# A change to a kernel

A Trainium2 kernel in raw Bass. Each change is traced through the code before it is run; then its result is given, and at the end why.

## The inputs

From the reference program:

~~~python
kernel_name = 'mk_recurrent_d2_jaxref_r8_d492d1'
~~~

The reference program's inputs, by name, type and shape:

~~~text
L0_attn_x: float32 [16, 256, 128]
L0_attn_A: float32 [64, 64]
L0_attn_Bw: float32 [64, 128]
L0_attn_Bb: float32 [64]
L0_attn_Cw: float32 [128, 64]
L0_attn_Cb: float32 [128]
L0_attn_Dw: float32 [128, 128]
L0_attn_Db: float32 [128]
L0_attn_W_ih: float32 [384, 128]
L0_attn_b_ih: float32 [384]
L0_attn_W_hh: float32 [384, 128]
L0_attn_b_hh: float32 [384]
L0_attn_proj_w: float32 [128, 128]
L0_attn_proj_b: float32 [128]
L0_attn_gate_w: float32 [2, 128]
L0_attn_gate_b: float32 [2]
L0_ffn_Wr: float32 [128, 8]
L0_ffn_W1: float32 [8, 128, 512]
L0_ffn_b1: float32 [8, 512]
L0_ffn_W2: float32 [8, 512, 128]
L0_ffn_b2: float32 [8, 128]
L1_attn_wq: float32 [1024, 128]
L1_attn_bq: float32 [1024]
L1_attn_wk: float32 [1024, 128]
L1_attn_bk: float32 [1024]
L1_attn_wv: float32 [1024, 128]
L1_attn_bv: float32 [1024]
L1_attn_wo: float32 [128, 1024]
L1_attn_bo: float32 [128]
L1_ffn_router_w: float32 [160, 128]
L1_ffn_expert_bias: float32 [160]
L1_ffn_w_gate: float32 [160, 64, 128]
L1_ffn_w_down: float32 [160, 128, 64]
L1_ffn_w_gate_shared: float32 [64, 128]
L1_ffn_w_down_shared: float32 [128, 64]
~~~

## The kernel

This version passes the check below. Parts that the changes do not touch are left out, as marked.

~~~python
from contextlib import ExitStack
import numpy as np
import concourse.bass as bass
from concourse import mybir
ALU = mybir.AluOpType
ACT = mybir.ActivationFunctionType
F32 = mybir.dt.float32
BF16 = mybir.dt.bfloat16
I32 = mybir.dt.int32
F32R = mybir.dt.float32r
U8 = mybir.dt.uint8
AX_X = mybir.AxisListType.X
P = 128
B, T = 16, 256
NTOK = B * T
NT = NTOK // P
NG = NTOK // 512
E0, F0 = 8, 512
FC = F0 // P
CAP0 = int(NTOK * 1.25 / E0)
SLOTS0 = 2 * CAP0 * E0
UNITS0 = 2 * CAP0 // 256
STEPS_MOE = UNITS0 * E0 * 4
STEPS_BEFORE = 40
STEPS_RESIDENT = 0
EPS = 1e-5
HEADS, HD = 16, 64
PAIRS = HEADS // 2
E1, TOPK1, F1 = 160, 8, 64
SLOT_TILES = -(-(NTOK * TOPK1 // P + E1 // 2) // 8) * 8
SLOTS = SLOT_TILES * P
NBODY = SLOT_TILES // 8
HB = B // 2
class Count:
    def __init__(self, sem):
        self.sem, self.n = sem, 0
    def raised_by(self, ins):
        self.n += 1
        ins.then_inc(self.sem, 1)
        return self.n
def build(nc, x, gin_w, half_w, misc_w, cols, rows, b2, w1, b1, w2,
          attn_w, attn_cols, attn_rows, router, router_row, w_gate, w_down, shared_gate, shared_down,
          jcols, sel_w, iotas, out):
    with ExitStack() as ctx:
        def sb(name, shape, dt=F32):
            return ctx.enter_context(nc.sbuf_tensor(name, shape, dt))
        def bank(name):
            return ctx.enter_context(nc.psum_tensor(name, [P, 512], F32))
        def sem(name):
            return ctx.enter_context(nc.semaphore(name))
# ... lines 51 to 66 left out
        def sb(name, shape, dt=F32, stack=layer0):
            return stack.enter_context(nc.sbuf_tensor(name, shape, dt))
# ... lines 69 to 83 left out
        slots0_xT = sb("slots0_xT", [P, 256])
        slots0_y = sb("slots0_y", [P, 2, P])
        second = sb("second", [P, NT, P])
        slot_to = sb("slot_to", [P, NT, 2], I32)
# ... lines 88 to 96 left out
        zg = sb("zg", [P, 16])
        omz = sb("omz", [P, 16])
        newn = sb("newn", [P, 16])
        scr = hist_g[:, :, :].rearrange("p b t -> p (b t)")
        scr2 = hist_s[:, :, :].rearrange("p b t -> p (b t)")
        layer0.close()
        def sb(name, shape, dt=F32):
            return ctx.enter_context(nc.sbuf_tensor(name, shape, dt))
        def under(name, before, shape, dt):
            with ExitStack() as stack:
                if before:
                    stack.enter_context(nc.sbuf_tensor(name + "_before", [P, before], F32))
                return stack.enter_context(nc.sbuf_tensor(name, shape, dt))
        w_high1 = under("w_high1", NTOK, [P, 2 * HEADS * HD], F32R)
        gate1 = sb("gate1", [P, E1 * F1])
        down_stack = ExitStack()
        down1 = down_stack.enter_context(nc.sbuf_tensor("down1", [P, E1 // 2, P], F32))
        down_stack.close()
        comb = sb("comb", [P, NT, E1])
        place = sb("place", [P, NT, E1])
        w_high0 = under("w_high0", NTOK // 2, [P, 2 * HEADS * HD], F32R)
        att = sb("att", [P, NT, P])
        chosen = att[:, :, :].rearrange("p n d -> p (n d)")[:, 0:NT * E1 // 2].bitcast(BF16) \
            .rearrange("p (n e) -> p n e", e=E1)
        att_flat = att[:, :, :].rearrange("p n d -> p (n d)")
        w_qk_high = [w_high0[:, :], w_high1[:, :]]
        hsT = gate1[:, 0:NTOK]
        w_low = under("w_low", 0, [P, 2 * HEADS * HD], F32R)
        aw = sb("aw", [P, 4, HEADS * HD])
        acols = sb("acols", [P, 2, PAIRS])
        arows = sb("arows", [P, HEADS * HD + P])
        sg_w = sb("sg_w", [P, F1])
        sd_w = sb("sd_w", [F1, P])
        place8 = sb("place8", [P, NT, TOPK1])
        slot = sb("slot", [P, NT, TOPK1], I32)
        w8 = sb("w8", [P, NT, TOPK1])
        top8 = sb("top8", [P, NT, TOPK1])
        pair_row = sb("pair_row", [1, 4 * P], U8)
        edge = sb("edge", [P, SLOT_TILES])
        iota = sb("iota", [P, P + E1 // 2])
        slot_iota, pair_iota = iota[:, 0:P], iota[:, P:P + E1 // 2]
        jcol = sb("jcol", [P, 4])
        tile_e = sb("tile_e", [P, 4])
        tile_edge = sb("tile_edge", [P, 4])
        tile_u8 = sb("tile_u8", [P, 4], U8)
        rows_g = sb("rows_g", [P, 16, P])
        small = rows_g[:, :, :].rearrange("p n d -> p (n d)")
        rT = small[:, 0:E1]
        cnt_f, cnt_inc, cnt_even, first_odd = (small[:, E1 + E1 // 2 * k:E1 + E1 // 2 * (k + 1)] for k in range(4))
        sel_f = small[:, E1:E1 + 63]
        cnt_i = small[:, 3 * E1:3 * E1 + E1 // 2].bitcast(I32)
        rrow, offs = small[0:1, 4 * E1:5 * E1], small[:, 5 * E1:6 * E1]
        junk = small[:, 6 * E1:8 * E1].rearrange("p (k e) -> p k e", e=E1)
        par_row = small[:, 8 * E1:8 * E1 + 4 * P]
        bias_b = par_row[0:65, 0:E1 // 2].bitcast(BF16)
        bf = small[:, 8 * E1 + 4 * P:].bitcast(BF16)
        upper_b, ones_b, sel_b, tile_tot = bf[:, 0:P], bf[:, P:2 * P], bf[:, 2 * P:2 * P + 63], bf[0:NT, 320:320 + E1]
        attn_stack = ExitStack()
        def sb(name, shape, dt=F32, stack=attn_stack):
            return stack.enter_context(nc.sbuf_tensor(name, shape, dt))
        xb = sb("xb", [P, 2 * P])
        xr = sb("xr", [P, 2, T], F32R)
        qT = sb("qT", [P, 2, 2, T], F32R)
        kT = sb("kT", [P, 2, 2, T], F32R)
        v_sb = sb("v_sb", [P, 2, 2, P])
        probs = sb("probs", [P, 2, 2, T])
        probsT = sb("probsT", [P, 2, 2, T])
        negmax = sb("negmax", [P, 2, 2])
        sums = sb("sums", [P, 4, 2, 2])
        rsums = sb("rsums", [P, 2, 2])
        ctx_sb = sb("ctx_sb", [P, 2, P])
        ctxT = sb("ctxT", [P, 2 * P])
        attn_stack.close()
        def sb(name, shape, dt=F32):
            return ctx.enter_context(nc.sbuf_tensor(name, shape, dt))
        slots_x = sb("slots_x", [P, 2, 512])
        slots_xT = sb("slots_xT", [P, 2, 512])
        hid = sb("hid", [P, 2, 512])
        hidT = sb("hidT", [P, 2, 512])
        own = rows_g[:, 8:16, :].rearrange("p (h s) d -> p h (s d)", h=2)
        slots_y = sb("slots_y", [P, 2, 512])
        ps_rec = [bank("ps_rec0"), bank("ps_rec1")]
        ps_up = [bank("ps_up0"), bank("ps_up1")]
        ps_y = ctx.enter_context(nc.psum_tensor("ps_y", [P, 2, 512], F32))
        ps_t = [bank("ps_t0"), bank("ps_t1")]
        ps_r, ps_n, ps_zv, ps_rows = ps_rec[0], ps_rec[1], ps_t[0], ps_t[1]
        ps_qk, ps_v, ps_s, ps_ctx, ps_o = ps_rec[0], ps_rec[1], ps_up, ps_t[0], ps_t[1]
        x_loaded = [sem(f"x_loaded{c}") for c in range(4)]
        consts_loaded = sem("consts_loaded")
        w1_loaded = [sem("w1_loaded0"), sem("w1_loaded1")]
        w2_loaded = [sem("w2_loaded0"), sem("w2_loaded1")]
        dve_done = sem("dve_done")
        centred = sem("centred")
        squared = sem("squared")
        var_ready = sem("var_ready")
        std_ready = sem("std_ready")
        xn_ready = sem("xn_ready")
        turned = sem("turned")
        xnT_ready = sem("xnT_ready")
        gin_mm = sem("gin_mm")
        gin_act = sem("gin_act")
        gin_dve = sem("gin_dve")
        biases_ready = sem("biases_ready")
        bias_rows = sem("bias_rows")
        zeros_ready = sem("zeros_ready")
        logits_ready = sem("logits_ready")
        shifted = sem("shifted")
        exps_ready = sem("exps_ready")
        onehot_ready = sem("onehot_ready")
        ranks_ready = sem("ranks_ready")
        slots0_ready = sem("slots0_ready")
        zeroed0 = sem("zeroed0")
        first_scaled = sem("first_scaled")
        scattered0 = [sem("scattered0_even"), sem("scattered0_odd")]
        gathered0 = [sem("rows0_gathered_even"), sem("rows0_gathered_odd")]
        rnn_ready = sem("rnn_ready")
        ssm_ready = sem("ssm_ready")
        r_done = sem("r_done")
        n_done = sem("n_done")
        zv_done = sem("zv_done")
        thr_ready = sem("thr_ready")
        thzv_ready = sem("thzv_ready")
        sumn_ready = sem("sumn_ready")
        cand_ready = sem("cand_ready")
        x0_in = sem("x0_in")
        x0_turned = sem("x0_turned")
        x0T_ready = sem("x0T_ready")
        y0_out = sem("y0_out")
        y0_stored = sem("y0_stored")
        up_ready = sem("up_ready")
        gelu_ready = sem("gelu_ready")
        down_done = sem("down_done")
        dve_step = sem("dve_step")
        silu_th = sem("silu_th")
        acc_final = sem("acc_final")
        y_ready = sem("y_ready")
        y_scaled = sem("y_scaled")
        y_used = sem("y_used")
        x1_ready = sem("x1_ready")
        stored = sem("stored")
        table_ready = sem("table_ready")
        attn_loaded = sem("attn_loaded")
        experts_loaded = sem("experts_loaded")
        probs1_mm = sem("probs1_mm")
        probs1_ready = sem("probs1_ready")
        chosen_ready = sem("chosen_ready")
        counts_mm = sem("counts_mm")
        tot_ready = sem("tot_ready")
        place_mm = sem("place_mm")
        place_ready = sem("place_ready")
        slots_ready = sem("slots_ready")
        scattered = [sem("scattered_even"), sem("scattered_odd")]
        zeroed = sem("zeroed")
        table_stored = sem("table_stored")
        table_loaded = sem("table_loaded")
        bias_split = sem("bias_split")
        top_found = sem("top_found")
        marked = sem("marked")
        place_read = sem("place_read")
        xb_ready = sem("xb_ready")
        wq_scaled = sem("wq_scaled")
        w_split = sem("w_split")
        xr_high = sem("xr_high")
        xr_ready = sem("xr_ready")
        qk_high = sem("qk_high")
        q_mm = sem("q_mm")
        qk_ready = sem("qk_ready")
        v_mm = sem("v_mm")
        v_ready = sem("v_ready")
        scores_done = sem("scores_done")
        max_ready = sem("max_ready")
        exp_done = sem("exp_done")
        tr_done = sem("tr_done")
        pt_copied = [sem("pt_copied0"), sem("pt_copied1")]
        pv_done = sem("pv_done")
        normed = sem("normed")
        ctxt_done = sem("ctxt_done")
        ctxT_ready = sem("ctxT_ready")
        out_done = sem("out_done")
        o_evicted = sem("o_evicted")
        weights_done = sem("weights_done")
        acc1_used = sem("acc1_used")
        own_ready = sem("own_ready")
        shared_mm = sem("shared_mm")
        shared_ready = sem("shared_ready")
        shared_y = sem("shared_y")
        y1_ready = sem("y1_ready")
        y1_silu = sem("y1_silu")
        y1_done = sem("y1_done")
        gathered = [sem(f"gathered{i}") for i in range(16)]
        x_in, x_turned, xT_ready, up1_done, silu1_done, h_turned, hT_ready, down1_done, y_out, y_stored = (
            [sem(f"{name}{h}") for h in range(2)] for name in
            ("x_in", "x_turned", "xT_ready", "up1_done", "silu1_done", "h_turned", "hT_ready",
             "down1_done", "y_out", "y_stored"))
        recip_done = sem("recip_done")
        xs_dram = nc.dram_tensor("xs_dram", (SLOTS, P), F32, kind="Internal").ap()
        ys_dram = nc.dram_tensor("ys_dram", (SLOTS, P), F32, kind="Internal").ap()
        xs0_dram = nc.dram_tensor("xs0_dram", (SLOTS0 + 2 * NTOK, P), F32, kind="Internal").ap()
        ys0_dram = nc.dram_tensor("ys0_dram", (SLOTS0 + P, P), F32, kind="Internal").ap()
        pair_dram = nc.dram_tensor("pair_dram", (4 * P,), U8, kind="Internal").ap()
        par_dram = nc.dram_tensor("par_dram", (4 * P,), F32, kind="Internal").ap()
        block = ctx.enter_context(nc.Block())
        @block.sync
        def _(sp):
            xd = x.rearrange("(n p) d -> p n d", p=P)
            for c in range(4):
                sp.dma_start(x_tok[:, 8 * c:8 * c + 8, :], xd[:, 8 * c:8 * c + 8, :]).then_inc(x_loaded[c], 16)
            sp.wait_ge(zeros_ready, 1)
            with sp.Fori(0, SLOTS0 // 1024) as i:
                sp.dma_start(xs0_dram[bass.ds(i * 1024, 1024), :].rearrange("(p r) d -> p (r d)", p=P), zeros[:, :]) \
                    .then_inc(zeroed0, 16)
            sp.dma_start(ys0_dram[SLOTS0:, :], zeros[:, 0:P]).then_inc(zeroed0, 16)
            with sp.Fori(0, SLOTS // 1024) as i:
                sp.dma_start(xs_dram[bass.ds(i * 1024, 1024), :].rearrange("(p r) d -> p (r d)", p=P), zeros[:, :]) \
                    .then_inc(zeroed, 16)
            def load_unit(g):
                sp.dma_start(slots0_x[:, :, :], xs0_dram[bass.ds(g * 256, 256), :].rearrange("(s p) d -> p s d", p=P)) \
                    .then_inc(x0_in, 16)
            for k in range(2):
                sp.wait_ge(scattered0[k], 16 * NT)
            load_unit(0)
            sp.sem_inc(y0_stored, 16)
            with sp.Fori(0, UNITS0 * E0) as g:
                sp.wait_ge(x0_turned, g + 1)
                load_unit((g + 1) % (UNITS0 * E0))
                sp.wait_ge(y0_out, g + 2)
                sp.dma_start(ys0_dram[bass.ds(g * 256, 256), :].rearrange("(s p) d -> p s d", p=P),
                             slots0_y[:, :, :]).then_inc(y0_stored, 16)
            sp.wait_ge(x1_ready, NG)
            sp.wait_ge(x0_in, 16 * (UNITS0 * E0 + 1))
            for dst, src in ((rT, router), (rrow, router_row), (sg_w[:, :], shared_gate),
                             (sd_w[:, :], shared_down), (aw[:, :, :], attn_w.rearrange("p (k n) -> p k n", k=4)),
                             (acols[:, :, :], attn_cols.rearrange("p (k n) -> p k n", k=2)),
                             (arows[:, :], attn_rows.partition_broadcast(P)), (jcol[:, :], jcols),
                             (sel_f, sel_w), (iota[:, :], iotas)):
                sp.dma_start(dst, src).then_inc(attn_loaded, 16)
            sp.dma_start(gate1[:, :], w_gate).then_inc(experts_loaded, 16)
            sp.wait_ge(table_ready, 2)
            sp.dma_start(pair_dram.rearrange("(p c) -> p c", p=P), tile_u8[:, :]).then_inc(table_stored, 16)
            sp.dma_start(par_dram.rearrange("(p c) -> p c", p=P), tile_edge[:, :]).then_inc(table_stored, 16)
            sp.wait_ge(table_stored, 32)
            sp.dma_start(pair_row[:, :], pair_dram.rearrange("(a n) -> a n", a=1)).then_inc(table_loaded, 16)
            sp.dma_start(par_row, par_dram.partition_broadcast(P)).then_inc(table_loaded, 16)
            sp.wait_ge(weights_done, 2 * 128)
            sp.dma_start(down1[:, :, :], w_down.rearrange("p (k n) -> p k n", n=P)).then_inc(experts_loaded, 16)
            def load_slots(it, h):
                sp.dma_start(slots_x[:, h, :].rearrange("p (s d) -> p s d", d=P),
                             xs_dram[bass.ds(it * 1024 + h * 512, 512), :].rearrange("(s p) d -> p s d", p=P)) \
                    .then_inc(x_in[h], 16)
            for k in range(2):
                sp.wait_ge(scattered[k], 16 * NT * TOPK1 // 2)
            sp.wait_ge(o_evicted, HB)
            for h in range(2):
                load_slots(0, h)
                sp.wait_ge(x_turned[h], 1)
                load_slots(1, h)
                sp.sem_inc(y_stored[h], 16)
            with sp.Fori(0, NBODY) as it:
                for h in range(2):
                    sp.wait_ge(x_turned[h], it + 2)
                    load_slots((it + 2) % NBODY, h)
                for h in range(2):
                    sp.wait_ge(y_out[h], it + 2)
                    sp.dma_start(ys_dram[bass.ds(it * 1024 + h * 512, 512), :].rearrange("(s p) d -> p s d", p=P),
                                 slots_y[:, h, :].rearrange("p (s d) -> p s d", d=P)).then_inc(y_stored[h], 16)
            outd = out.rearrange("(n p) d -> p n d", p=P)
            for g in range(NG):
                sp.wait_ge(y1_done, g + 1)
                sp.dma_start(outd[:, 4 * g:4 * g + 4, :], x_tok[:, 4 * g:4 * g + 4, :]).then_inc(stored, 16)
            sp.wait_ge(stored, 16 * NG)
            sp.wait_ge(zeroed, 16 * (SLOTS // 1024))
            for h in range(2):
                sp.wait_ge(x_in[h], 16 * (NBODY + 2))
                sp.wait_ge(y_stored[h], 16 * (NBODY + 1))
        @block.gpsimd
        def _(pool):
            nc.gpsimd.memset(zeros[:, :], 0.0).then_inc(zeros_ready, 1)
            def load_expert(e):
                pool.dma_start(w1_sb[:, e % 2, :], w1[e]).then_inc(w1_loaded[e % 2], 16)
                pool.dma_start(w2_sb[:, e % 2, :, :], w2[e].rearrange("(c p) d -> p c d", p=P)) \
                    .then_inc(w2_loaded[e % 2], 16)
            load_expert(0)
            load_expert(1)
            pool.wait_ge(slots0_ready, 1)
            pool.wait_ge(zeroed0, 16 * (SLOTS0 // 1024 + 1))
            pool.wait_ge(rnn_ready, STEPS_RESIDENT + 1)
            for n in range(NT):
                for k in range(2):
                    if n:
                        pool.wait_ge(scattered0[k], 16 * n)
                    nc.gpsimd.indirect_dma_start(xs0_dram, bass.IndirectOffsetOnAxis(ap=slot_to[:, n, k:k + 1], axis=0),
                                                 xn_tok[:, n, :], None).then_inc(scattered0[k], 16)
            for e in range(2, E0):
                pool.wait_ge(down_done, 4 * UNITS0 * (e - 1))
                load_expert(e)
            for k in range(2):
                pool.wait_ge(scattered0[k], 16 * NT)
            pool.wait_ge(y0_stored, 16 * (UNITS0 * E0 + 1))
            pool.wait_ge(rnn_ready, STEPS_BEFORE + STEPS_MOE + STEPS_RESIDENT + 1)
            for n in range(NT):
                for k, dst in enumerate((xn_tok, second)):
                    if n:
                        pool.wait_ge(gathered0[k], 16 * n)
                    nc.gpsimd.indirect_dma_start(dst[:, n, :], None, ys0_dram,
                                                 bass.IndirectOffsetOnAxis(ap=slot_from[:, n, k:k + 1], axis=0)) \
                        .then_inc(gathered0[k], 16)
            pool.wait_ge(slots_ready, 1)
            pool.wait_ge(zeroed, 16 * (SLOTS // 1024))
            for n in range(NT):
                for k in range(TOPK1):
                    if n or k >= 2:
                        pool.wait_ge(scattered[k % 2], 16 * (n * (TOPK1 // 2) + k // 2))
                    nc.gpsimd.indirect_dma_start(xs_dram, bass.IndirectOffsetOnAxis(ap=slot[:, n, k:k + 1], axis=0),
                                                 xn_tok[:, n, :], None).then_inc(scattered[k % 2], 16)
            for h in range(2):
                pool.wait_ge(y_stored[h], 16 * (NBODY + 1))
            for i in range(NT * TOPK1):
                if i >= 16:
                    pool.wait_ge(acc1_used, i - 15)
                if i >= 2:
                    pool.wait_ge(gathered[(i - 2) % 16], 16 * ((i - 2) // 16 + 1))
                nc.gpsimd.indirect_dma_start(rows_g[:, i % 16, :], None, ys_dram,
                                             bass.IndirectOffsetOnAxis(
                                                 ap=slot[:, i // TOPK1, i % TOPK1:i % TOPK1 + 1], axis=0)) \
                    .then_inc(gathered[i % 16], 16)
        @block.scalar
        def _(act):
            act.dma_start(misc[:, :], misc_w).then_inc(consts_loaded, 16)
            act.dma_start(ginw[:, :], gin_w).then_inc(consts_loaded, 16)
            act.dma_start(halfw[:, :], half_w).then_inc(consts_loaded, 16)
            act.dma_start(cols_sb[:, :], cols).then_inc(consts_loaded, 16)
            act.dma_start(rows_sb[:, :], rows).then_inc(consts_loaded, 16)
            act.dma_start(b2_sb[:, :], b2.partition_broadcast(P)).then_inc(consts_loaded, 16)
            act.dma_start(b1_sb[:, :], b1).then_inc(consts_loaded, 16)
            def layer_norm(layer, scratch):
                for c in range(4):
                    act.wait_ge(centred, 4 * layer + c + 1)
                    nc.scalar.activation(scratch[:, 1024 * c:1024 * c + 1024],
                                         xn_tok[:, 8 * c:8 * c + 8, :].rearrange("p n d -> p (n d)"),
                                         ACT.Square).then_inc(squared, 1)
                act.wait_ge(var_ready, layer + 1)
                nc.scalar.activation(ln_std[:, :], ln_sq[:, :], ACT.Sqrt, bias=eps_col[:, :], scale=1.0 / P) \
                    .then_inc(std_ready, 1)
            layer_norm(0, scr2)
            for g in range(NG):
                act.wait_ge(turned, g + 1)
                nc.scalar.copy(xnT[:, 512 * g:512 * g + 512], ps_t[g % 2][:, :]).then_inc(xnT_ready, 1)
                if g == 0:
                    act.wait_ge(biases_ready, 1)
                for k in range(2):
                    act.wait_ge(gin_mm, 4 * g + k + 1)
                    nc.scalar.activation(gin[:, k, 2 * g:2 * g + 2, :],
                                         ps_up[k][:, :].rearrange("p (b t) -> p b t", b=2),
                                         ACT.Identity, bias=gin_bias[:, k:k + 1]).then_inc(gin_act, 1)
            act.wait_ge(shifted, 1)
            nc.scalar.activation(scr[:, 0:256], scr[:, 0:256], ACT.Exp).then_inc(exps_ready, 1)
            nc.scalar.activation(gate[:, :, :], gate[:, :, :], ACT.Tanh, scale=0.5).then_inc(exps_ready, 1)
            def step(t):
                act.wait_ge(r_done, t + 1)
                nc.scalar.activation(th_r[:, :], ps_r[:, 0:16], ACT.Tanh, scale=0.5).then_inc(thr_ready, 1)
                act.wait_ge(zv_done, t + 1)
                nc.scalar.activation(th_zv[:, :, :].rearrange("p k b -> p (k b)"), ps_zv[:, 0:32], ACT.Tanh,
                                     scale=0.5).then_inc(thzv_ready, 1)
                act.wait_ge(sumn_ready, t + 1)
                nc.scalar.activation(cand[:, :], sumn[:, :], ACT.Tanh, scale=0.5).then_inc(cand_ready, 1)
            def rows_out(g):
                act.wait_ge(x0_turned, g + 1)
                nc.scalar.copy(slots0_xT[:, :], ps_rows[:, 0:256]).then_inc(x0T_ready, 1)
            def unit(e, g):
                for j, chunks in enumerate(((0,), (1, 2), (3,), ())):
                    step(STEPS_BEFORE + g * 4 + j)
                    for c in chunks:
                        act.wait_ge(up_ready, g * 4 + c + 1)
                        if c >= 2:
                            act.wait_ge(down_done, g * 4 + c - 1)
                        nc.scalar.activation(h_sb[:, c % 2, :], ps_up[c % 2][:, 0:256], ACT.Gelu,
                                             bias=b1_sb[:, bass.ds(e * 4 + c, 1)]).then_inc(gelu_ready, 1)
                rows_out(g + 1)
            act.wait_ge(consts_loaded, 16 * 7)
            nc.scalar.activation(h_sb[:, 0, 0:16], ident[:, 0:16], ACT.Gelu)
            with act.Fori(0, STEPS_BEFORE // 4) as u:
                for j in range(4):
                    step(u * 4 + j)
            rows_out(0)
            with act.Fori(0, E0) as e:
                with act.Fori(0, UNITS0) as i:
                    unit(e, e * UNITS0 + i)
            with act.Fori((STEPS_BEFORE + STEPS_MOE) // 4, T // 4) as u:
                for j in range(4):
                    step(u * 4 + j)
            for n in range(NT):
                act.wait_ge(y_ready, n + 1)
                nc.scalar.mul(gin[:, 1, n // 2, 128 * (n % 2):128 * (n % 2) + 128], ps_up[n % 2][:, 0:128],
                              gate[:, n, 0:1]).then_inc(y_scaled, 1)
            for c in range(4):
                act.wait_ge(acc_final, c + 1)
                nc.scalar.activation(gin[:, 0, :, :].rearrange("p b t -> p (b t)")[:, 1024 * c:1024 * c + 1024],
                                     xn_tok[:, 8 * c:8 * c + 8, :].rearrange("p n d -> p (n d)"), ACT.Tanh, scale=0.5) \
                    .then_inc(silu_th, 1)
            layer_norm(1, att_flat)
            for g in range(NG):
                act.wait_ge(turned, NG + g + 1)
                nc.scalar.copy(xnT[:, 512 * g:512 * g + 512], ps_t[g % 2][:, :]).then_inc(xnT_ready, 1)
            act.wait_ge(attn_loaded, 16 * 10)
            nc.scalar.mul(acols[:, 0, :], acols[:, 0, :], HD ** -0.5).then_inc(wq_scaled, 1)
            nc.scalar.mul(aw[:, 0, :], aw[:, 0, :], HD ** -0.5).then_inc(wq_scaled, 1)
            for n in range(NT):
                act.wait_ge(probs1_mm, n + 1)
                nc.scalar.activation(comb[:, n, :], ps_rec[n % 2][:, 0:E1], ACT.Sigmoid).then_inc(probs1_ready, 1)
            def copy_inputs(b, x):
                nc.scalar.activation(xb[:, :], xnT[:, bass.ds((b % B) * T, T)], ACT.Identity).then_inc(xb_ready, 1)
            def inputs_high(b, x):
                nc.scalar.activation(xr[:, 0, :], xnT[:, bass.ds((b % B) * T, T)], ACT.Identity).then_inc(xr_high, 1)
            def qk_out(p, j, x, waits):
                act.wait_ge(q_mm, p + 1 + x)
                if waits:
                    act.wait_ge(scores_done, p * 2 - 2)
                nc.scalar.activation(qT[:, j % 2, 0, :], ps_qk[:, 0:T], ACT.Identity, bias=acols[:, 0, j:j + 1])
                nc.scalar.activation(kT[:, j % 2, 0, :], ps_qk[:, T:2 * T], ACT.Identity, bias=acols[:, 1, j:j + 1]) \
                    .then_inc(qk_high, 1)
            def probs_out(h, waits):
                act.wait_ge(tr_done, h + 1)
                if waits:
                    act.wait_ge(pv_done, h - 1)
                nc.scalar.copy(probsT[:, 1, :, :].rearrange("p c t -> p (c t)"), ps_y[:, 1, :]) \
                    .then_inc(pt_copied[1], 1)
            def ctx_out(p, waits):
                act.wait_ge(ctxt_done, p + 1)
                if waits:
                    act.wait_ge(out_done, p)
                nc.scalar.copy(ctxT[:, :], ps_v[:, T:2 * T]).then_inc(ctxT_ready, 1)
# ... lines 528 to 571 left out
            def xT_out(it, h):
                act.wait_ge(x_turned[h], it + 1)
                nc.scalar.copy(slots_xT[:, h, :], ps_rec[h][:, :]).then_inc(xT_ready[h], 1)
            def silu(it, h):
                act.wait_ge(up1_done[h], it + 1)
                act.wait_ge(h_turned[h], it + 1)
                nc.scalar.activation(hid[:, h, :], ps_up[h][:, :], ACT.Silu).then_inc(silu1_done[h], 1)
# ... lines 579 to 601 left out
            def turn(g, layer=0):
                pe.wait_ge(xn_ready, 4 * layer + g // 2 + 1)
                if g >= 2:
                    pe.wait_ge(xnT_ready, NG * layer + g - 1)
                for s in range(4):
                    last = nc.tensor.transpose(ps_t[g % 2][:, 128 * s:128 * s + 128], xn_tok[:, 4 * g + s, :], ident)
                last.then_inc(turned, 1)
# ... lines 609 to 629 left out
            def keep_warm(n):
                for _ in range(n):
                    nc.tensor.matmul(ps_y[:, 1, :], warm_b[:, 0:P], warm_b[:, 0:512], start=True, stop=True)
            def input_r(t):
                nc.tensor.matmul(ps_r[:, 0:16], ident, gin[:, 0, :, t], start=True, stop=False, skip_group_check=True)
            def input_zv(t):
                nc.tensor.matmul(ps_zv[:, 0:32], ident, gin[:, 1:3, :, t], start=True, stop=False,
                                 skip_group_check=True)
# ... lines 638 to 658 left out
            def turn_rows(g):
                pe.wait_ge(x0_in, 16 * (g + 1))
                if not isinstance(g, int):
                    pe.wait_ge(x0T_ready, g)
                for s in range(2):
                    last = nc.tensor.transpose(ps_rows[:, P * s:P * s + P], slots0_x[:, s, :], ident)
                last.then_inc(x0_turned, 1)
            def up(g, ep, wbuf, j):
                if j == 0:
                    pe.wait_ge(x0T_ready, g + 1)
                    pe.wait_ge(w1_loaded[wbuf], 16 * (ep + 1))
                if j >= 2:
                    pe.wait_ge(gelu_ready, g * 4 + j - 1)
                nc.tensor.matmul(ps_up[j % 2][:, 0:256], w1_sb[:, wbuf, P * j:P * j + P], slots0_xT[:, :],
                                 start=True, stop=True).then_inc(up_ready, 1)
            def down(g, ep, wbuf, j):
                pe.wait_ge(gelu_ready, g * 4 + j + 1)
                if j == 0:
                    pe.wait_ge(w2_loaded[wbuf], 16 * (ep + 1))
                    pe.wait_ge(y0_out, g + 1)
                for s in range(2):
                    last = nc.tensor.matmul(ps_y[:, 0, P * s:P * s + P], h_sb[:, j % 2, P * s:P * s + P],
                                            w2_sb[:, wbuf, j, :], start=(j == 0 and s == 0), stop=(j == 3),
                                            skip_group_check=True)
                last.then_inc(down_done, 1)
            def unit(g, ep, wbuf):
                def last_early():
                    down(g, ep, wbuf, 2)
                    turn_rows(g + 1)
                t = STEPS_BEFORE + g * 4
                step(t, lambda: up(g, ep, wbuf, 0), lambda: up(g, ep, wbuf, 1))
                step(t + 1, lambda: up(g, ep, wbuf, 2), lambda: down(g, ep, wbuf, 0))
                step(t + 2, lambda: up(g, ep, wbuf, 3), lambda: down(g, ep, wbuf, 1))
                step(t + 3, last_early, lambda: down(g, ep, wbuf, 3))
# ... lines 693 to 757 left out
            def three_passes(dst, left, right):
                for k, (a_, b_) in enumerate(((0, 0), (0, 1), (1, 0))):
                    last = nc.tensor.matmul(dst, left[a_], right[b_], start=(k == 0), stop=(k == 2))
                return last
            def qk_mm(b, j, p, x):
                if not (isinstance(p, int) and p == 0):
                    pe.wait_ge(qk_ready, p + x)
                if j == 0:
                    pe.wait_ge(xr_ready, b + 1 + x)
                for k in range(2):
                    cols_k = slice(HEADS * HD * k + P * j, HEADS * HD * k + P * j + P)
                    last = three_passes(ps_qk[:, T * k:T * k + T],
                                        (w_qk_high[x][:, cols_k],
                                         w_low[:, cols_k]),
                                        (xr[:, 0, :], xr[:, 1, :]))
                last.then_inc(q_mm, 1)
            def v_mm_(b, j, p, x, ctx_before):
                pe.wait_ge(xb_ready, b + 1 + x)
                if not (isinstance(p, int) and p == 0):
                    pe.wait_ge(v_ready, p + x)
                if ctx_before:
                    pe.wait_ge(ctxT_ready, p - 2)
                for i in range(2):
                    last = nc.tensor.matmul(ps_v[:, P * i:P * i + P], xb[:, P * i:P * i + P],
                                            aw[:, 2, P * j:P * j + P], start=True, stop=True)
                last.then_inc(v_mm, 1)
            def both_scores(j):
                for i in range(2):
                    for k, (a_, b_) in enumerate(((0, 0), (0, 1), (1, 0))):
                        for a in range(2):
                            rows_a = slice(HD * a, HD * a + HD)
                            last = nc.tensor.matmul(ps_s[a][:, T * i:T * i + T],
                                                    qT[rows_a, j % 2, a_, P * i:P * i + P], kT[rows_a, j % 2, b_, :],
                                                    start=(k == 0), stop=(k == 2))
                            if i == 1 and k == 2:
                                last.then_inc(scores_done, 1)
            def turn_probs(h, p, a, waits):
                pe.wait_ge(exp_done, h * 2 + 2)
                if waits:
                    pe.wait_ge(pt_copied[a], p)
                for kc in range(2):
                    for i in range(2):
                        last = nc.tensor.transpose(ps_y[:, a, T * kc + P * i:T * kc + P * i + P],
                                                   probs[:, a, i, P * kc:P * kc + P], ident)
                last.then_inc(tr_done, 1)
            def values(h, p, j, a, x, waits):
                pe.wait_ge(pt_copied[a], p + 1)
                pe.wait_ge(v_ready, p + 1 + x)
                if a == 0 and waits:
                    pe.wait_ge(normed, p)
                for i in range(2):
                    for kc in range(2):
                        last = nc.tensor.matmul(ps_ctx[:, P * i + HD * a:P * i + HD * a + HD],
                                                probsT[:, a, kc, P * i:P * i + P],
                                                v_sb[:, j % 2, kc, HD * a:HD * a + HD],
                                                start=(kc == 0), stop=(kc == 1))
                last.then_inc(pv_done, 1)
            def turn_ctx(p, last_v):
                pe.wait_ge(normed, p + 1)
                pe.wait_ge(v_ready, last_v)
                for i in range(2):
                    last = nc.tensor.transpose(ps_v[:, T + P * i:T + P * i + P], ctx_sb[:, i, :], ident)
                last.then_inc(ctxt_done, 1)
            def project(p, j, b_out):
                pe.wait_ge(ctxT_ready, p + 1)
                if j == 0 and b_out is not None:
                    pe.wait_ge(o_evicted, b_out)
                for i in range(2):
                    last = nc.tensor.matmul(ps_o[:, P * i:P * i + P], ctxT[:, P * i:P * i + P],
                                            aw[:, 3, P * j:P * j + P], start=(j == 0 and i == 0), stop=(j == PAIRS - 1),
                                            skip_group_check=True)
                last.then_inc(out_done, 1)
# ... lines 830 to 875 left out
            def turn_slots(it, h):
                pe.wait_ge(x_in[h], 16 * (it + 1))
                if not isinstance(it, int):
                    pe.wait_ge(xT_ready[h], it)
                for s in range(4):
                    last = nc.tensor.transpose(ps_rec[h][:, P * s:P * s + P], slots_x[:, h, P * s:P * s + P], ident)
                last.then_inc(x_turned[h], 1)
            def turn_hidden(it, h):
                pe.wait_ge(silu1_done[h], it + 2)
                for s in range(4):
                    last = nc.tensor.transpose(ps_y[:, h, P * s:P * s + P], hid[:, h, P * s:P * s + P], ident)
                last.then_inc(h_turned[h], 1)
# ... lines 888 to 936 left out
        def _(dve):
            steps = Count(dve_done)
            def chain(ins):
                dve.wait_ge(dve_done, steps.raised_by(ins))
            def across(col, shape):
                return col.unsqueeze(len(shape) - 1).to_broadcast(shape)
            V = nc.vector
# ... lines 944 to 981 left out
            def s3(a, k):
                return scr[:, a:a + NT * k].rearrange("p (n e) -> p n e", e=k)
# ... lines 984 to 1062 left out
            def unit(e, g):
                for j in range(4):
                    step(STEPS_BEFORE + g * 4 + j)
                dve.wait_ge(down_done, g * 4 + 4)
                dve.wait_ge(y0_stored, 16 * (g + 1))
                V.tensor_tensor(slots0_y[:, :, :], ps_y[:, 0, 0:256].rearrange("p (s d) -> p s d", d=P),
                                b2_sb[:, bass.ds(e * P, P)].unsqueeze(1).to_broadcast([P, 2, P]), ALU.add) \
                    .then_inc(y0_out, 1)
# ... lines 1071 to 1125 left out
            def mark(n):
                dve.wait_ge(top_found, n + 1)
                V.match_replace(out=place[:, n, :], in_to_replace=top8[:, n, :], in_values=comb[:, n, :],
                                imm_value=-1.0).then_inc(marked, 1)
# ... lines 1130 to 1155 left out
            def placed(n):
                dve.wait_ge(place_read, n + 1)
                V.tensor_tensor(place[:, n, :], place[:, n, :], chosen[:, n, :], ALU.mult).then_inc(place_ready, 1)
            def places_of(n):
                dve.wait_ge(place_ready, n + 1)
                return V.max(place8[:, n, :], place[:, n, :])
# ... lines 1162 to 1180 left out
            chain(V.tensor_scalar(tile_e[:, :], tile_e[:, :], float(E1 // 2 - 1), None, ALU.min))
            V.tensor_copy(tile_u8[:, :], tile_e[:, :]).then_inc(table_ready, 1)
            for c in range(4):
                last = V.scalar_tensor_tensor(out=junk[:, c % 2, 0:E1 // 2], in0=pair_iota, scalar=tile_e[:, c:c + 1],
                                              in1=first_odd, op0=ALU.is_equal, op1=ALU.mult,
                                              accum_out=tile_edge[:, c:c + 1])
                chain(last)
            V.scalar_tensor_tensor(out=tile_edge[:, :], in0=jcol[:, :], scalar=-float(P), in1=tile_edge[:, :],
                                   op0=ALU.mult, op1=ALU.add).then_inc(table_ready, 1)
            chain(V.tensor_reduce(ln_sum[:, :], top8[:, :, :], AX_X, ALU.add))
            chain(V.tensor_scalar(ln_sum[:, :], ln_sum[:, :], 1e-9, None, ALU.add))
            chain(V.reciprocal(ln_mean[:, :], ln_sum[:, :]))
            def weights_of(n, k):
                if not (isinstance(n, int) and n == 0 and k < 2):
                    dve.wait_ge(weights_done, n * TOPK1 + k - 1)
                V.scalar_tensor_tensor(out=junk[:, k % 2, :], in0=place[:, n, :], scalar=place8[:, n, k:k + 1],
                                       in1=comb[:, n, :], op0=ALU.is_equal, op1=ALU.mult,
                                       accum_out=w8[:, n, k:k + 1]).then_inc(weights_done, 1)
            def add_row(m, t4, k):
                n = m * 4 + t4
                dve.wait_ge(gathered[(t4 % 2) * 8 + k], 16 * (m * 2 + t4 // 2 + 1))
                row = rows_g[:, (t4 % 2) * 8 + k, :]
                if k == 0:
                    V.tensor_scalar(xn_tok[:, n, :], row, w8[:, n, 0:1], None, ALU.mult).then_inc(acc1_used, 1)
                else:
                    dve.wait_ge(acc1_used, m * 32 + t4 * 8 + k)
                    V.scalar_tensor_tensor(out=xn_tok[:, n, :], in0=row, scalar=w8[:, n, k:k + 1],
                                           in1=xn_tok[:, n, :], op0=ALU.mult, op1=ALU.add).then_inc(acc1_used, 1)
            def inputs_low(b, x):
                dve.wait_ge(xr_high, b + 1 + x)
                V.tensor_tensor(xr[:, 1, :], xnT[:, bass.ds((b % B) * T, T)], xr[:, 0, :].bitcast(F32), ALU.subtract) \
                    .then_inc(xr_ready, 1)
            def qk_low(p, j, x):
                dve.wait_ge(qk_high, p + 1 + x)
                for k, dst in enumerate((qT, kT)):
                    last = V.scalar_tensor_tensor(out=dst[:, j % 2, 1, :], in0=ps_qk[:, T * k:T * k + T],
                                                  scalar=acols[:, k, j:j + 1], in1=dst[:, j % 2, 0, :].bitcast(F32),
                                                  op0=ALU.add, op1=ALU.subtract)
                last.then_inc(qk_ready, 1)
            def values_out(p, j, x, waits):
                dve.wait_ge(v_mm, p + 1 + x)
                if waits:
                    dve.wait_ge(pv_done, p * 2 - 2)
                V.tensor_tensor(v_sb[:, j % 2, :, :], ps_v[:, 0:2 * P].rearrange("p (i d) -> p i d", i=2),
                                arows[:, P * j:P * j + P].unsqueeze(1).to_broadcast([P, 2, P]), ALU.add) \
                    .then_inc(v_ready, 1)
            def probs_out(h, waits):
                dve.wait_ge(tr_done, h + 1)
                if waits:
                    dve.wait_ge(pv_done, h - 1)
                V.tensor_copy(probsT[:, 0, :, :].rearrange("p c t -> p (c t)"), ps_y[:, 0, :]).then_inc(pt_copied[0], 1)
            def normalise(p, j, waits):
                dve.wait_ge(pv_done, p * 2 + 2)
                V.reciprocal(rsums[:, :, :], sums[:, j % 4, :, :]).then_inc(recip_done, 1)
                dve.wait_ge(recip_done, p + 1)
                if waits:
                    dve.wait_ge(ctxt_done, p)
                V.tensor_tensor(ctx_sb[:, :, :].rearrange("p i (a d) -> p (i a) d", a=2),
                                ps_ctx[:, 0:2 * P].rearrange("p (k d) -> p k d", k=4),
                                rsums[:, :, :].rearrange("p i a -> p (i a)").unsqueeze(2).to_broadcast([P, 4, HD]),
                                ALU.mult).then_inc(normed, 1)
            def output_out(b):
                dve.wait_ge(out_done, b * PAIRS + PAIRS)
                V.tensor_tensor(att[:, bass.ds(b * 2, 2), :], ps_o[:, 0:2 * P].rearrange("p (i d) -> p i d", i=2),
                                arows[:, HEADS * HD:].unsqueeze(1).to_broadcast([P, 2, P]), ALU.add) \
                    .then_inc(o_evicted, 1)
            def attend(b, x, first):
                for j in range(PAIRS):
                    p = b * PAIRS + j
                    for a in range(2):
                        dve.wait_ge(scores_done, p * 2 + a + 1)
                        V.tensor_reduce(negmax[:, a, :], ps_s[a][:, :].rearrange("p (i t) -> p i t", i=2), AX_X,
                                        ALU.max, negate=True).then_inc(max_ready, 1)
                    for k in range(4):
                        if x == 0:
                            weights_of(b * 4 + j // 2, j % 2 * 4 + k)
                        else:
                            add_row(b - HB, j // 2, j % 2 * 4 + k)
                    probs_out(p * 2, not (first and j == 0))
                    qk_low(p + 1, (j + 1) % PAIRS, x)
                    if j == PAIRS - 2:
                        inputs_low(b + 1, x)
                    values_out(p + 1, (j + 1) % PAIRS, x, not (first and j == 0))
                    if j == 1 and not first:
                        output_out(b - 1)
                    if not (first and j == 0):
                        normalise(p - 1, (j - 1) % PAIRS, not (first and j == 1))
            def attend_half(b0, x):
                inputs_low(b0, x)
                qk_low(b0 * PAIRS, 0, x)
                values_out(b0 * PAIRS, 0, x, False)
                attend(b0, x, True)
                with dve.Fori(b0 + 1, b0 + HB) as b:
                    attend(b, x, False)
                p = (b0 + HB) * PAIRS
                normalise(p - 1, (p - 1) % PAIRS, True)
                output_out(b0 + HB - 1)
            attend_half(0, 0)
            dve.wait_ge(weights_done, NT * TOPK1)
            chain(V.tensor_tensor(w8[:, :, :], w8[:, :, :], across(ln_mean[:, :], [P, NT, TOPK1]), ALU.mult))
            chain(V.tensor_scalar(w8[:, :, :], w8[:, :, :], 2.5, None, ALU.mult))
            dve.wait_ge(table_loaded, 32)
            chain(V.tensor_copy(edge[0:F1, :], par_row[0:F1, 0:SLOT_TILES]))
            chain(V.tensor_scalar(edge[F1:P, :], par_row[F1:P, 0:SLOT_TILES], -1.0, 0.5, ALU.mult, ALU.add))
            dve.sem_inc(y_out[1], 1)
            with dve.Fori(0, NBODY) as it:
                for h in range(2):
                    V.tensor_tensor(own[:, h, :].rearrange("p (s n) -> p s n", n=P),
                                    slot_iota.unsqueeze(1).to_broadcast([P, 4, P]),
                                    edge[:, bass.ds(it * 8 + h * 4, 4)].unsqueeze(2).to_broadcast([P, 4, P]),
                                    ALU.is_lt).then_inc(own_ready, 1)
                for h in range(2):
                    dve.wait_ge(h_turned[h], it + 2)
                    dve.wait_ge(own_ready, it * 2 + h + 1)
                    V.tensor_tensor(hidT[:, h, :], ps_y[:, h, :], own[:, h, :], ALU.mult).then_inc(hT_ready[h], 1)
                dve.wait_ge(down1_done[1], it + 1)
                dve.wait_ge(y_stored[1], 16 * (it + 1))
                V.tensor_copy(slots_y[:, 1, :], ps_t[1][:, :]).then_inc(y_out[1], 1)
            V.tensor_copy(w_qk_high[1], w_qk_high[0]).then_inc(w_split, 1)
            dve.wait_ge(w_split, 2)
            attend_half(HB, 1)
            for g in range(NG):
                q = slice(4 * g, 4 * g + 4)
                dve.wait_ge(shared_y, g + 1)
                dve.wait_ge(acc1_used, 32 * g + 32)
                V.tensor_tensor(xn_tok[:, q, :], xn_tok[:, q, :],
                                ps_y[:, g % 2, :].rearrange("p (n d) -> p n d", d=P), ALU.add).then_inc(y1_ready, 1)
            for g in range(NG):
                q = slice(4 * g, 4 * g + 4)
                dve.wait_ge(y1_silu, g + 1)
                chain(V.tensor_tensor(xn_tok[:, q, :], xn_tok[:, q, :], att[:, q, :], ALU.mult))
                V.tensor_tensor(x_tok[:, q, :], x_tok[:, q, :], xn_tok[:, q, :], ALU.add).then_inc(y1_done, 1)
def kernel(**inputs):
    import concourse.bacc as _bacc
    from concourse.bass_utils import run_bass_kernel_spmd as _run
    I = {k: np.asarray(v) for k, v in inputs.items()}
    f = np.float32
    def padT(w):
        m = np.zeros((P, P), w.dtype)
        m[:w.shape[1], :w.shape[0]] = w.T
        return m
    wih, whh = I["L0_attn_W_ih"], I["L0_attn_W_hh"]
    gin_w = np.concatenate([wih[0:128].T, wih[128:256].T, padT(I["L0_attn_Bw"]), wih[256:384].T], 1)
    cw = padT(I["L0_attn_Cw"])
    cw[64], cw[65] = I["L0_attn_Cb"], I["L0_attn_Db"]
    half_w = np.concatenate([whh[0:128].T, whh[128:256].T, whh[256:384].T, padT(I["L0_attn_A"]),
                             cw, I["L0_attn_proj_w"].T], 1)
    desc = np.tile(np.arange(8, 0, -1, dtype=f)[None], (P, 1))
    slot_base = np.tile(np.array([e * 2 * CAP0 + k * CAP0 - 1 for k in range(2) for e in range(E0)], f)[None], (P, 1))
    spare = np.array([[SLOTS0 + k * NTOK + n * P + p for n in range(NT) for k in range(2)] for p in range(P)], f)
    misc = np.concatenate([np.eye(P, dtype=f), np.triu(np.ones((P, P), f)), np.ones((P, P), f),
                           I["L0_attn_Dw"].T, desc, I["L0_ffn_Wr"], I["L0_attn_gate_w"].T, slot_base, spare], 1)
    bb = np.zeros((P, 1), f)
    bb[:64, 0] = I["L0_attn_Bb"]
    cols = np.concatenate([I["L0_attn_b_ih"].reshape(3, P).T, I["L0_attn_b_hh"].reshape(3, P).T, bb,
                           np.zeros((P, 1), f)], 1)
    rows = np.concatenate([I["L0_attn_Cb"], I["L0_attn_Db"], I["L0_attn_proj_b"], np.zeros(8, f),
                           I["L0_attn_gate_b"]])[None]
    arrays = {
        "x": I["L0_attn_x"].reshape(NTOK, P), "gin_w": gin_w, "half_w": half_w, "misc_w": misc, "cols": cols,
        "rows": rows, "b2": I["L0_ffn_b2"].reshape(-1), "w1": I["L0_ffn_W1"],
        "b1": I["L0_ffn_b1"].reshape(E0 * FC, P).T, "w2": I["L0_ffn_W2"],
        "attn_w": np.concatenate([I["L1_attn_wq"].T, I["L1_attn_wk"].T, I["L1_attn_wv"].T,
                                  I["L1_attn_wo"].T.reshape(PAIRS, P, P).transpose(1, 0, 2).reshape(P, -1)], 1),
        "attn_cols": np.concatenate([I["L1_attn_bq"].reshape(PAIRS, P).T, I["L1_attn_bk"].reshape(PAIRS, P).T], 1),
        "attn_rows": np.concatenate([I["L1_attn_bv"], I["L1_attn_bo"]]),
        "router": I["L1_ffn_router_w"].T, "router_row": I["L1_ffn_expert_bias"][None],
        "w_gate": I["L1_ffn_w_gate"].transpose(2, 0, 1).reshape(P, -1),
        "w_down": I["L1_ffn_w_down"].reshape(E1 // 2, 2, P, F1).transpose(1, 3, 0, 2).reshape(P, -1),
        "shared_gate": I["L1_ffn_w_gate_shared"].T, "shared_down": I["L1_ffn_w_down_shared"].T,
        "jcols": np.arange(4 * P, dtype=f).reshape(P, 4), "sel_w": np.tile(np.eye(63, dtype=f)[31], (P, 1)),
        "iotas": np.concatenate([np.arange(P, dtype=f)[None] * np.where(np.arange(P) < F1, 1, -1).astype(f)[:, None],
                                 np.tile(np.arange(E1 // 2, dtype=f)[None], (P, 1))], 1),
    }
    arrays = {k: np.ascontiguousarray(v) for k, v in arrays.items()}
    nc = _bacc.Bacc("TRN2", target_bir_lowering=False, num_devices=1)
    aps = {k: nc.dram_tensor(k, v.shape, mybir.dt.from_np(v.dtype), kind="ExternalInput").ap()
           for k, v in arrays.items()}
    out = nc.dram_tensor("out", (NTOK, P), F32, kind="ExternalOutput").ap()
    build(nc, out=out, **aps)
    r = _run(nc, [arrays], core_ids=[0])
    return r.results[0]["out"].reshape(B, T, P)
~~~

## The check

Each version is built for the chip and then run in the instruction-level simulator with its race detector on. The run must end, and the outputs must be finite and agree with the reference within bounds. A version can fail by a data race, a semaphore race, a deadlock, NaN or inf, wrong values, a read of memory that it has not written, or a refusal by the build. The simulator fills memory that was never written with NaN and refuses most reads of bytes that still belong to an earlier tile. The race detector takes semaphore waits and drains, with what follows from them, as order. Queue order serves between TensorE's matmuls and transposes, except in the row-tile case below; on another engine it does not order a compute instruction's write after an earlier compute instruction's read, whatever the distance. It also counts as data races, when nothing orders them, two engines on one PSUM bank and 32-partition quadrant, reads included; two matmuls from different row tiles of one tiling mode into one bank and quadrant; and two Pool instructions in which different Q7 cores both read or both write the same 16 partitions, the cores being counted from each operand's start partition. A wait on an engine's compute instruction covers its earlier compute instructions. Most reads of SBUF or PSUM bytes last written under another tensor's name are refused, padding included.

## Change 1, to the kernel above

~~~diff
--- before.py
+++ after.py
@@ -199,6 +199,7 @@
         biases_ready = sem("biases_ready")
         bias_rows = sem("bias_rows")
         zeros_ready = sem("zeros_ready")
+        paused = sem("paused")
         logits_ready = sem("logits_ready")
         shifted = sem("shifted")
         exps_ready = sem("exps_ready")
@@ -377,6 +378,9 @@
                     .then_inc(w2_loaded[e % 2], 16)
             load_expert(0)
             load_expert(1)
+            pauses = Count(paused)
+            def rest(where):
+                pool.wait_ge(paused, pauses.raised_by(nc.gpsimd.memset(where, 0.0)))
             pool.wait_ge(slots0_ready, 1)
             pool.wait_ge(zeroed0, 16 * (SLOTS0 // 1024 + 1))
             pool.wait_ge(rnn_ready, STEPS_RESIDENT + 1)
@@ -384,6 +388,7 @@
                 for k in range(2):
                     if n:
                         pool.wait_ge(scattered0[k], 16 * n)
+                    rest(slots0_y[:, :, :].rearrange("p s d -> p (s d)"))
                     nc.gpsimd.indirect_dma_start(xs0_dram, bass.IndirectOffsetOnAxis(ap=slot_to[:, n, k:k + 1], axis=0),
                                                  xn_tok[:, n, :], None).then_inc(scattered0[k], 16)
             for e in range(2, E0):
@@ -406,6 +411,7 @@
                 for k in range(TOPK1):
                     if n or k >= 2:
                         pool.wait_ge(scattered[k % 2], 16 * (n * (TOPK1 // 2) + k // 2))
+                    rest(small[:, 1792:2048])
                     nc.gpsimd.indirect_dma_start(xs_dram, bass.IndirectOffsetOnAxis(ap=slot[:, n, k:k + 1], axis=0),
                                                  xn_tok[:, n, :], None).then_inc(scattered[k % 2], 16)
             for h in range(2):
~~~

### Trace

1. The diff, hunk by hunk.
 - Hunk 1 adds the semaphore `paused`.
 - Hunk 2 adds `pauses = Count(paused)` and `rest(where)` on Pool: a memset to 0.0 that raises `paused` by 1, then a Pool wait for that count.
 - Hunk 3 calls `rest` on `slots0_y` flattened to 256 columns, before each of the 32 x 2 scatters into `xs0_dram`.
 - Hunk 4 calls `rest(small[:, 1792:2048])` before each of the 32 x 8 scatters into `xs_dram`. `small` is `rows_g` flattened.

2. Semaphore `paused`. Only Pool raises it and only Pool waits on it. The first call raises to 1 and waits for 1; call 64 reaches 64; the first call in layer 1 reaches 65, the last 64 + 256 = 320. Each wait follows its own memset, so no other increment can meet it early. The declared semaphores come to roughly 150, against the 256 on the core, of which some are reserved, so one more should fit. There is no cycle: the wait depends only on a memset already issued.

3. Legality. Both operands are SBUF, fp32, 128 partitions from partition 0, with 256 contiguous columns. Pool may write these; neither is PSUM. Two consecutive memsets of the same bytes are separated by the `paused` wait, which also meets the Trainium skill's warning (GPSIMD Engine Reference) that consecutive Pool instructions do not hold the Q7 cores together.

4. Hunk 3: can a memset of `slots0_y` meet the DVE write in `unit`, or the SP store?
 - The last memset (n=31, k=1) is complete before its scatter is issued, because Pool waits on `paused`.
 - SP then does `sp.wait_ge(scattered0[k], 16 * NT)` for both k, i.e. 512 each, and only afterwards `sp.sem_inc(y0_stored, 16)`.
 - The first DVE write has `dve.wait_ge(y0_stored, 16 * (g + 1))`, 16 at g=0. The chain is memset, scatter, SP, DVE, so the write is ordered after.
 - The SP store waits for `y0_out` and is later still. Every byte it stores is rewritten by DVE first. No printed line touches `slots0_y` earlier.

5. Hunk 4: what lives in `small[:, 1792:2048]`? With E1 = 160, `par_row` is 1280:1792, and `bf = small[:, 8 * E1 + 4 * P:]` is 1792:2048. It holds `upper_b`, `ones_b`, `sel_b` and `tile_tot`. `junk` is 960:1280 and stays clear, as do `offs` and `par_row`. Could zeroing corrupt the routing? Pool first waits `slots_ready` at 1. The slots derive from `place8`, which follows `place_mm`. The lines raising `slots_ready` and issuing the matmuls on `bf` are left out, so full ordering there is not shown, though it is plausible that all placing is finished by then.

6. Second user of those bytes: `own = rows_g[:, 8:16, :]`, which is `small[:, 1024:2048]`. `own[:, 0]` is 1024:1536 and `own[:, 1]` is 1536:2048. The memset covers the upper half of `own[:, 1]`. DVE writes `own[:, 1, :]` at it=0 of its NBODY loop and reads it into `hidT`. What orders the 256 memsets before that write?

7. Trace the DVE waits before that write.
 - `attend_half(0, 0)` waits on attention semaphores and `weights_done`; with x=0 it calls `weights_of`, not `add_row`, so `gathered` is not waited on.
 - Then come `weights_done`, `dve_done` and `table_loaded` at 32.
 - SP issues the loads that raise `table_loaded` before its `scattered[k]` waits, so they carry nothing from Pool's scatter loop.
 - The `own` writes themselves have no wait in front. `h_turned` and `own_ready` are waited on only after both writes.

8. Does order come through `scattered`? SP waits for 16*32*8/2 = 2048 on each, then `sp.wait_ge(o_evicted, HB)`, and only then `load_slots(0, h)`. The eighth `o_evicted` comes from `output_out(HB - 1)`, DVE's last act in `attend_half`. `x_in`, `x_turned` and `h_turned` start after it, and DVE meets `h_turned[1] >= 2` only after writing `own`. No printed line takes `scattered` to DVE in time.

9. In the other direction, no memset waits for DVE beyond `slots_ready`, raised before attention. So memset n=31, k=7 and the first `own[:, 1, :]` write are unordered writes to columns 1792:2048 on two engines. If the memset came late it would zero the mask. Before the change Pool first touched `rows_g` in the final gathers, behind `pool.wait_ge(y_stored[h], 16 * (NBODY + 1))`.

10. Later places. The final gathers into `rows_g` follow all the memsets on Pool through `paused`, and follow the body loop through `y_stored`. The scatters' own waits are unchanged.

11. Weighing. Hunk 3 is closed by `y0_stored`, and the new semaphore is sound. Hunk 4 lets Pool memsets overlap DVE's first `own[:, 1, :]` write with no chain between them, which the detector should report whatever the timing. Wrong values from a late memset depend on the schedule and rank below. The forecast is a data race on `rows_g`.

Verdict before the run: it fails with a data race (chance of passing: 5 in 100).

### Result

The version failed with a data race.

~~~text
RaceCondition: Single-core race (core 0)
WRITE(rows_g) without proper synchronization with prior op WRITE(rows_g) which is Pool instruction #716, but this WRITE is only synchronized with Pool instructions through #136.
Prior Instruction I-2391 :  PL Memset wait:S[scattered_odd]>=2000 out=[dt.float32@rows_g_set+1792:[[2048, 128], [1, 256]]] mode=Const constant=0  update:S[paused]++1
Current Instruction I-11088 : DVE TensorTensor out=[dt.float32@rows_g_set+1536:[[2048, 128], [1, 512]]] in=[dt.float32@iota_set:[[208, 128], [0, 4], [1, 128]], dt.float32@edge_set:R[DVE_tmp_11093][[336, 128], [1, 4], [0, 128]]] op=AluOpType.is_lt  update:S[own_ready]++1
~~~

## Why change 1 failed

Another version passed the same check. Against the failing version:

~~~diff
--- before.py
+++ after.py
@@ -1289,6 +1289,7 @@
             chain(V.tensor_copy(edge[0:F1, :], par_row[0:F1, 0:SLOT_TILES]))
             chain(V.tensor_scalar(edge[F1:P, :], par_row[F1:P, 0:SLOT_TILES], -1.0, 0.5, ALU.mult, ALU.add))
             dve.sem_inc(y_out[1], 1)
+            dve.wait_ge(paused, NT * (2 + TOPK1))
             with dve.Fori(0, NBODY) as it:
                 for h in range(2):
                     V.tensor_tensor(own[:, h, :].rearrange("p (s n) -> p s n", n=P),
~~~

`own` and `small` are both views of `rows_g`. `rest(small[:, 1792:2048])` runs on Pool before each of the 256 layer-1 scatters. `own[:, 1, :]` covers 1536:2048, and DVE writes it at the top of its NBODY loop, with no wait on Pool in front. In the message the memset waits for `scattered_odd` at 2000 = 16 × (31·4 + 1), which is n=31, k=3. The DVE `is_lt` write starts at 1536 with 512 columns, so it is the h=1 write, and DVE was ordered only through Pool #136. The earliest order after the scatters goes through SP's `scattered` waits and `load_slots`, and reaches DVE at `h_turned`, after the write.

Hunk 1 adds `dve.wait_ge(paused, NT * (2 + TOPK1))`: 32 × 10 = 320 = 64 + 256, every memset. That is a real cure.

The deciding rule is the message's missing synchronisation; the architecture page also calls unsynchronised access by independent engines a hazard. A chip can be harmed (not run): a memset landing between the `own` write and its read into `hidT` zeroes mask columns, so those hidden values are lost. Whether it does depends on timing.

The trace in hindsight. Steps 6 to 9 decided it: `own[:, 1]` at 1536:2048 overlaps the memset's 1792:2048, and no printed line takes `scattered` to DVE in time. Step 9 used n=31, k=7 as its example; the message names k=3, and both are unordered with the write. Step 2's 320 agrees with the repair's 32 × 10, and its semaphore estimate holds: 148 printed plus `paused`. Step 5 rested on left-out lines for `slots_ready` and `bf`; the passing version keeps the same memsets, so the check found nothing there, nor in hunk 3. In the kernel before change 1 `own` was safe because Pool first wrote `rows_g` after `y_stored`.

To carry over. When an added write uses a scratch view, list every other view of the same tensor, and for each later writer on another engine find a wait that covers the last added write before that writer's first trip, not merely before its first read.
